# A change to a kernel

A Trainium2 kernel in raw Bass. Each change is traced through the code before it is run; then its result is given, and at the end why.

## The inputs

From the reference program:

~~~python
kernel_name = 'mk_decoder_preln_d1_seqx_r4_3a53ca'
~~~

The reference program's inputs, by name, type and shape:

~~~text
x: float32 [2, 1024, 256]
ctx_1024: float32 [2, 154, 256]
mask_BxS2_ik1: int32 [2, 154]
mask_1xSxS2_ik1: int32 [1, 1024, 154]
L0_attn_ln1_w: float32 [256]
L0_attn_ln1_b: float32 [256]
L0_attn_ln2_w: float32 [256]
L0_attn_ln2_b: float32 [256]
L0_attn_in_proj_w: float32 [1160, 256]
L0_attn_conv_w: float32 [640, 4]
L0_attn_conv_b: float32 [640]
L0_attn_dt_bias: float32 [8]
L0_attn_A_log: float32 [8]
L0_attn_D_param: float32 [8]
L0_attn_norm_w: float32 [512]
L0_attn_out_proj_w: float32 [256, 512]
L0_attn_fc_w: float32 [1024, 256]
L0_attn_fc_b: float32 [1024]
L0_attn_proj_w: float32 [256, 1024]
L0_attn_proj_b: float32 [256]
L0_xattn_Wq: float32 [256, 256]
L0_xattn_bq: float32 [256]
L0_xattn_Wk: float32 [256, 256]
L0_xattn_bk: float32 [256]
L0_xattn_Wv: float32 [256, 256]
L0_xattn_bv: float32 [256]
L0_xattn_Wo: float32 [256, 256]
L0_xattn_bo: float32 [256]
L0_ffn_Wg: float32 [256, 12]
L0_ffn_Wup: float32 [12, 256, 1024]
L0_ffn_bup: float32 [12, 1024]
L0_ffn_Wdown: float32 [12, 1024, 256]
L0_ffn_bdown: float32 [12, 256]
~~~

## The kernel

This version passes the check below. Parts that the changes do not touch are left out, as marked.

~~~python
TW = 128
def build(nc, t):
    import concourse.bass as bass
    from concourse import mybir
    from concourse.alu_op_type import AluOpType as ALU
    from contextlib import ExitStack, contextmanager
    F32, U32, I32 = mybir.dt.float32, mybir.dt.uint32, mybir.dt.int32
    ACT = mybir.ActivationFunctionType
    AX = mybir.AxisListType.X
    ds = bass.ds
    P = 128
    B, L, D = t["x"].shape
    NT = B * L // P
    TG = 4
    NG = NT // TG
    GPB = NG // B
    GW = TG * P
    KB = D // P
    DI = t["out_proj"].shape[0]
    IB = DI // P
    NH = 8
    HD = DI // NH
    NS = 64
    TAPS = 4
    XB = IB + 2
    F = t["fc"].shape[1]
    FB = F // P
    AH, DK = 16, 16
    S2 = t["ctxT"].shape[2]
    KT = S2 // 2
    E, _, H = t["Wup"].shape
    HB = H // P
    NTOK = B * L
    SUB = TW // P
    ROWS = NTOK + TW
    MT = 80
    RW = D + 1 + E
    EPS = 1e-5
    NEG = -3.4028234663852886e38
    with ExitStack() as ctx:
        def sb(name, shape, dt=F32):
            return ctx.enter_context(nc.sbuf_tensor(name, shape, dt))
        def sem(name):
            return ctx.enter_context(nc.semaphore(name))
        ps = ctx.enter_context(nc.psum_tensor("ps", [P, 8, 512], F32))
        X = sb("X", [P, NT, D])
        HR = sb("HR", [P, NT, D])
        consts = sb("consts", [P, 4, P])
        ident, upto, after, ones = (consts[:, i, :] for i in range(4))
# ... lines 50 to 56 left out
        EP = t["in_proj"].shape[1]
        win = r1[:, 0:KB * EP].rearrange("p (k e) -> p k e", k=KB)
        wout = r1[:, KB * EP:KB * EP + IB * D].rearrange("p (k d) -> p k d", k=IB)
# ... lines 60 to 74 left out
        CO = {"ln1w": 0, "ln1b": 2, "ln2w": 4, "ln2b": 6, "fcb": 8, "bq": 16, "bk": 18, "normw": 20,
              "convw": 24, "convb": 24 + XB * TAPS}
        RO = {"dtb": 0, "alog": 8, "dpar": 16, "projb": 16 + DI, "bo": 16 + DI + D, "bv": 16 + DI + 2 * D, "tri": 16 + DI + 3 * D,
              "tstart": 16 + DI + 3 * D + E * E}
        slots = nc.dram_tensor("slots", [E * ROWS, RW], F32, kind="Internal").ap()
        def col(name, i):
            return colv[:, CO[name] + i:CO[name] + i + 1]
# ... lines 82 to 89 left out
        nrm = sb("nrm", [P, TG, D])
# ... lines 91 to 98 left out
        SCR = 11136
        scr = sb("scr", [P, SCR])
        at = [0]
        def cut(n):
            at[0] += n
            assert at[0] <= SCR, at
            return scr[:, at[0] - n:at[0]]
# ... lines 106 to 112 left out
        aU = cut(NH * P).rearrange("p (h n) -> p h n", h=NH)
# ... lines 114 to 116 left out
        ygat = cut(TG * DI).rearrange("p (k n) -> p k n", k=TG)
# ... lines 118 to 124 left out
        yT = sb("yT", [P, IB, P])
        sq = sb("sq", [P, DI])
        mk = sb("mk", [P, S2])
        small = {n: sb("s_" + n, [P, TG, NH]) for n in
                 ("raw", "abs", "e", "w", "lw", "wm", "eq", "den", "q", "dt", "a")}
# ... lines 130 to 134 left out
        srs = sb("srs", [P, TG])
# ... lines 136 to 176 left out
        exp_in = [sem(f"exp_in{s}") for s in range(2)]
        acc_in, rows_out, pad_out, xt_in, acc_out = (sem(n) for n in ("acc_in", "rows_out", "pad_out", "xt_in", "acc_out"))
        dve_step = sem("dve_step")
        dve_pad, pool_pad, act_pad, pe_pad, sp_pad = (sem(n) for n in ("dve_pad", "pool_pad", "act_pad", "pe_pad", "sp_pad"))
        dve_names = ("ln_var n_ready nT_ready dt_abs dt_w a_ready conv_done xdt_ready gm_ready w_ready y1_ready "
                     "state_ready yg_ready rms_var h_done wout_ready "
                     "b_var b_n b_nT b_res "
                     "k_flat v_flat kv_ready c_var c_n c_nT c_q c_sc cx_ready c_out c_max "
                     "d_var d_n d_nT d_lg d_shift sel_ready pos_taken pos_ready cw_ready cnt_ready tab_ready xT_ready meta_ready y_sum y_ready aneg_in").split()
        pe_names = ("nT_ps dt_ps x_ps z_ps c_ps xT_ps bg_ps seg_ps off_ps st_ps y_ps yT_ps op_ps "
                    "b_nT_ps b_up_ps b_dn_ps k_ps v_ps c_nT_ps q_ps sc_ps pT_ps val_ps ctx_ps cxT_ps co_ps "
                    "d_nT_ps lg_ps pos_ps t_ps u_ps dn_ps").split()
        act_names = ("ln_std dt_e dt_lw x_ev x_act z_act c_exp xs_ready e_ready ss_ready rms_std yT_ready "
                     "b_std b_gel c_std p_ready pT_ready cxT_ready d_ln d_std d_exp d_gel aneg_exp").split()
        pool_names = "aU_ready xsD_ready xw_ready sdec_ready y1d_ready b_x c_sub rows_gone y_gone".split()
        S = {n: sem(n) for n in dve_names + pe_names + act_names + pool_names}
        def bank(i, n=512):
            return ps[:, i, 0:n]
        def heads(ap):
            return ap.rearrange("p (h n) -> p h n", h=NH)
        def over(ap, n):
            return ap.unsqueeze(2).to_broadcast([ap.shape[0], ap.shape[1], n])
        @contextmanager
        def batch_groups(eng):
            with eng.Fori(0, B) as b:
                with eng.Fori(0, GPB) as gi:
                    yield b, gi, eng.snap(b * GPB + gi)
        def pad_experts(eng, first):
            eng.wait_ge(S["cnt_ready"], 1 + 1)
            with eng.Fori(first, first + E // 2) as e:
                used = eng.value_load(tabc[0:1, ds(e, 1)], min_val=0, max_val=NTOK)
                for r in range(SUB):
                    eng.dma_start(slots[ds(e * ROWS + used + r * P, P), :], padrow).then_inc(pad_out, 16)
        def load_expert(eng, e, s):
            for dst, src in ((wup[s], t["Wup"].rearrange("e (k p) f -> e p k f", p=P)),
                             (wdn[s], t["Wdown"].rearrange("e (k p) d -> e p k d", p=P)),
                             (bup[s][:, :], t["bup"])):
                eng.dma_start(dst, src[ds(e, 1)].squeeze(0)).then_inc(exp_in[s], 16)
            eng.dma_start(bdn[s][:, :], t["bdown"][ds(e, 1)].squeeze(0).partition_broadcast(P)).then_inc(exp_in[s], 16)
        block = ctx.enter_context(nc.Block())
        @block.sync
        def _(sp):
# ... lines 219 to 237 left out
            assert len(att) == 8
            sp.wait_ge(S["h_done"], NT + 1)
            sp.wait_ge(S["b_dn_ps"], NT + 1)
            load_expert(sp, 0, 0)
# ... lines 242 to 250 left out
            def read_tile(k):
                at_row = sp.value_load(tiletab[0:1, ds(k, 1)], min_val=0, max_val=E * ROWS - TW)
                sp.wait_ge(S["t_ps"], k + 1)
                sp.wait_ge(S["meta_ready"], k + 1)
                sp.sem_inc(sp_pad, 1)
                sp.dma_start(xt, slots[ds(at_row, TW), :].rearrange("(r p) n -> p r n", p=P)).then_inc(xt_in, 16)
            def feed(e, s, another):
                first = sp.value_load(tab[0:1, ds(E + e, 1)], min_val=0, max_val=60)
                tiles = sp.value_load(tab[0:1, ds(e, 1)], min_val=1, max_val=NTOK // TW)
                read_tile(first + 1)
                if another:
                    sp.wait_ge(S["dn_ps"], first * SUB + 1)
                    sp.sem_inc(sp_pad, 1)
                    load_expert(sp, e + 1, 1 - s)
                with sp.Fori(1, tiles) as j:
                    read_tile(sp.snap(first + j) + 1)
# ... lines 267 to 273 left out
        def _(dve):
            n = [0]
            def c(ins):
                n[0] += 1
                ins.then_inc(dve_step, 1)
            def f():
                dve.wait_ge(dve_step, n[0])
            def restart():
                if n[0]:
                    f()
                dve.sem_clear(dve_step)
                n[0] = 0
            TT, TS, STT = dve.tensor_tensor, dve.tensor_scalar, dve.scalar_tensor_tensor
            def moments(a, m, st=st, mean=mean, var=var):
                s = slice(a, a + m)
                c(TT(la[:, s], st[:, s, 1], st[:, s, 4], ALU.add))
                c(TT(lb[:, s], st[:, s, 1], st[:, s, 4], ALU.subtract))
                c(TT(lc[:, s], st[:, s, 2], st[:, s, 5], ALU.add))
                f()
                c(TS(mean[:, s], la[:, s], 0.5, None, ALU.mult))
                c(STT(var[:, s], lb[:, s], 0.25, lb[:, s], ALU.mult, ALU.mult))
                c(TS(lc[:, s], lc[:, s], 1.0 / D, EPS, ALU.mult, ALU.add))
                f()
                return TT(var[:, s], lc[:, s], var[:, s], ALU.add)
# ... lines 298 to 305 left out
            moments(0, NT).then_inc(S["ln_var"], 1)
            dve.wait_ge(S["ln_std"], 1 + 1)
            c(dve.reciprocal(rstd[:, :], std[:, :]))
            restart()
# ... lines 310 to 319 left out
            dve.wait_ge(prm_in, 8 * 16)
            TS(aneg[:, :], rowv[:, RO["alog"]:RO["alog"] + NH], 80.0, None, ALU.min).then_inc(S["aneg_in"], 1)
            dve.wait_ge(S["aneg_exp"], 1 + 1)
            c(TS(aneg[:, :], aneg[:, :], -1.0, None, ALU.mult))
            for k in range(IB):
                ins = TS(wout[:, k, :], wout[:, k, :], col("normw", k), None, ALU.mult)
                c(ins) if k < IB - 1 else ins.then_inc(S["wout_ready"], 1)
            dve.wait_ge(S["ln_std"], 2 + 1)
            c(dve.reciprocal(rstd[:, :], std[:, :]))
            restart()
            sm = {k: v[:, :, :] for k, v in small.items()}
            with dve.Fori(0, B) as b:
                dve.memset(state[0:NS, :], 0.0).then_inc(S["state_ready"], 1)
                dve.memset(pre[:, :, 0:TAPS - 1], 0.0).then_inc(dve_step, 1)
                dve.wait_ge(dve_step, 1)
                dve.sem_clear(dve_step)
                with dve.Fori(0, GPB) as gi:
                    g = dve.snap(b * GPB + gi)
                    dve.wait_ge(S["nT_ps"], KB * g + 1)
                    for j in range(TG):
                        i = TG * g + j
                        ins = TS(nrm[:, j, :], HR[:, ds(i, 1), :].squeeze(1), mean[:, ds(i, 1)], rstd[:, ds(i, 1)],
                                 ALU.subtract, ALU.mult)
                        c(ins) if j < TG - 1 else ins.then_inc(S["n_ready"], 1)
                    for k in range(KB):
                        dve.wait_ge(S["nT_ps"], KB * g + k + 1 + 1)
                        TS(nT[:, k, :], bank(k), col("ln1w", k), col("ln1b", k), ALU.mult, ALU.add).then_inc(S["nT_ready"], 1)
                    dve.wait_ge(S["dt_ps"], g + 1 + 1)
                    c(TT(sm["raw"], bank(7, TG * NH).rearrange("p (j h) -> p j h", j=TG),
                         rowv[:, RO["dtb"]:RO["dtb"] + NH].unsqueeze(1).to_broadcast([P, TG, NH]), ALU.add))
                    f()
                    STT(sm["abs"], sm["raw"], -1.0, sm["raw"], ALU.mult, ALU.max).then_inc(S["dt_abs"], 1)
                    dve.wait_ge(S["dt_e"], g + 1 + 1)
                    TS(sm["w"], sm["e"], 1.0, None, ALU.add).then_inc(S["dt_w"], 1)
                    dve.wait_ge(S["dt_w"], g + 1 + 1)
# ... lines 355 to 364 left out
                    f()
                    dve.wait_ge(S["dt_lw"], g + 1 + 1)
                    c(TT(sm["q"], sm["q"], sm["lw"], ALU.mult))
                    f()
# ... lines 369 to 373 left out
                    f()
                    TS(sm["a"], sm["a"], -104.0, None, ALU.max).then_inc(S["a_ready"], 1)
                    for k in range(XB):
                        pp = P if k < IB else NS
                        dve.wait_ge(S["x_ev"], XB * g + k + 1 + 1)
                        for w in range(TAPS):
                            wc = colv[0:pp, CO["convw"] + k * TAPS + w:CO["convw"] + k * TAPS + w + 1]
# ... lines 381 to 390 left out
                    def before(j):
                        s = j % 2
                        i = TG * g + j
                        dve.wait_ge(S["xs_ready"], i + 1 + 1)
                        TT(heads(xdt[s]), heads(xs[s]), over(small["dt"][:, j, :], HD), ALU.mult).then_inc(S["xdt_ready"], 1)
                        dve.wait_ge(S["bg_ps"], i + 1 + 1)
                        c(dve.tensor_copy(bst[s], ps[:, 5, 0:NS]))
                        TT(gm[s], ps[:, 5, P:2 * P], upto, ALU.mult).then_inc(S["gm_ready"], 1)
                    def main(j):
                        s = j % 2
                        i = TG * g + j
                        dve.wait_ge(S["gm_ready"], i + 1 + 1)
                        dve.wait_ge(S["e_ready"], i + 1 + 1)
                        TT(wgt[s], wgt[s], gm[s].unsqueeze(1).to_broadcast([P, NH, P]), ALU.mult).then_inc(S["w_ready"], 1)
                        dve.wait_ge(S["off_ps"], i + 1 + 1)
                        dve.wait_ge(S["yg_ready"], i + 1)
                        TT(heads(y1), heads(bank(7)), over(cexp[:, 0, j, :], HD), ALU.mult).then_inc(S["y1_ready"], 1)
                        dve.wait_ge(S["sdec_ready"], i + 1 + 1)
                        dve.wait_ge(S["st_ps"], i + 1 + 1)
                        TT(state[0:NS, :], sdec[0:NS, :], ps[0:NS, 0, :], ALU.add).then_inc(S["state_ready"], 1)
                        dve.wait_ge(S["y_ps"], i + 1 + 1)
                        dve.wait_ge(S["y1d_ready"], i + 1 + 1)
                        c(TT(y1, bank(6), y1, ALU.add))
                        f()
                        TT(ygat[:, j, :], y1, zs[:, j, :], ALU.mult).then_inc(S["yg_ready"], 1)
                    dve.wait_ge(S["c_exp"], g + 1 + 1)
                    dve.wait_ge(S["z_act"], TG * g + TG + 1)
                    before(0)
                    for j in range(TG):
                        if j + 1 < TG:
                            before(j + 1)
                        main(j)
                    dve.wait_ge(S["ss_ready"], TG * g + TG + 1)
                    TS(sv[:, :], ss[:, :], 1.0 / DI, EPS, ALU.mult, ALU.add).then_inc(S["rms_var"], 1)
                    dve.wait_ge(S["rms_std"], g + 1 + 1)
                    c(dve.reciprocal(srs[:, :], sstd[:, :]))
                    f()
                    for j in range(TG):
                        i = TG * g + j
                        dve.wait_ge(S["op_ps"], i + 1 + 1)
                        hr = HR[:, ds(i, 1), :].squeeze(1)
                        STT(hr, ps[:, 6 * (j % 2), 0:D], srs[:, j:j + 1], hr, ALU.mult, ALU.add).then_inc(S["h_done"], 1)
                    restart()
            def mlp_norm(g):
                for j in range(TG):
                    c(dve.bn_stats(gst[:, j, :], HR[:, ds(TG * g + j, 1), :].squeeze(1)))
                f()
                moments(0, TG, gst, gmean, gvar).then_inc(S["b_var"], 1)
                dve.wait_ge(S["b_std"], g + 1 + 1)
                c(dve.reciprocal(grstd, gstd))
                f()
                dve.wait_ge(S["b_nT_ps"], KB * g + 1)
                for j in range(TG):
                    ins = TS(nrm[:, j, :], HR[:, ds(TG * g + j, 1), :].squeeze(1), gmean[:, j:j + 1], grstd[:, j:j + 1],
                             ALU.subtract, ALU.mult)
                    c(ins) if j < TG - 1 else ins.then_inc(S["b_n"], 1)
            def mlp_turned(g):
                for k in range(KB):
                    dve.wait_ge(S["b_nT_ps"], KB * g + k + 1 + 1)
                    TS(nT[:, k, :], bank(k), col("ln2w", k), col("ln2b", k), ALU.mult, ALU.add).then_inc(S["b_nT"], 1)
            def mlp_residual(g, j):
                i = TG * g + j
                hr = HR[:, ds(i, 1), :].squeeze(1)
                dve.wait_ge(S["b_dn_ps"], i + 1 + 1)
                c(TT(hr, hr, ps[:, 6 + j % 2, 0:D], ALU.add))
                f()
                TT(hr, hr, rowv[:, RO["projb"]:RO["projb"] + D], ALU.add).then_inc(S["b_res"], 1)
            def block_stats(g):
                dve.wait_ge(S["b_x"], TG * g + TG + 1)
                dve.sem_inc(dve_pad, 1)
                for j in range(TG):
                    i = TG * g + j
                    c(dve.bn_stats(st[:, ds(i, 1), :].squeeze(1), X[:, ds(i, 1), :].squeeze(1)))
            def mlp_group(g, following, done):
                if following is not None:
                    mlp_norm(following)
                if done is not None:
                    block_stats(done)
                for j in range(TG):
                    mlp_residual(g, j)
                    if j == 1 and following is not None:
                        mlp_turned(following)
                restart()
            dve.wait_ge(S["h_done"], NT + 1)
            mlp_norm(0)
            dve.wait_ge(att_in, 8 * 16)
# ... lines 477 to 511 left out
            def gate_rows(gg):
                dve.wait_ge(S["d_std"], gg + 1 + 1)
                dve.wait_ge(S["rows_gone"], gg + 1)
                dve.sem_inc(dve_pad, 1)
                c(dve.tensor_copy(rowx[:, :, D], tokid[:, ds(TG * gg, TG)]))
                for j in range(TG):
                    ins = TS(rowx[:, j, 0:D], X[:, ds(TG * gg + j, 1), :].squeeze(1), gmean[:, j:j + 1], grstd[:, j:j + 1],
                             ALU.subtract, ALU.mult)
                    c(ins) if j < TG - 1 else ins.then_inc(S["d_n"], 1)
            def gate_turned(gg, k):
                dve.wait_ge(S["d_nT_ps"], KB * gg + k + 1 + 1)
                dve.sem_inc(dve_pad, 1)
                dve.tensor_copy(nT[:, k, :], bank(0)).then_inc(S["d_nT"], 1)
            def gate_top(gg):
                dve.wait_ge(S["lg_ps"], gg + 1 + 1)
# ... lines 527 to 582 left out
            def att_norm(g, j):
                i = TG * g + j
                dve.wait_ge(S["c_nT_ps"], KB * g + 1)
                ins = TS(nrm[:, j, :], X[:, ds(i, 1), :].squeeze(1), mean[:, ds(i, 1)], rstd[:, ds(i, 1)],
                         ALU.subtract, ALU.mult)
                c(ins) if j < TG - 1 else ins.then_inc(S["c_n"], 1)
            def att_turned(g, k):
                dve.wait_ge(S["c_nT_ps"], KB * g + k + 1 + 1)
                dve.tensor_copy(nT[:, k, :], bank(0)).then_inc(S["c_nT"], 1)
            def att_query(g):
                for k in range(KB):
                    dve.wait_ge(S["q_ps"], KB * g + k + 1 + 1)
                    TS(qT[:, k, :], bank(2 + k), col("bq", k), 1.0 / DK ** 0.5, ALU.add, ALU.mult).then_inc(S["c_q"], 1)
# ... lines 596 to 610 left out
            def first_group(g):
                return isinstance(g, int) and g == 0
            def att_normalise(g, j):
                dve.wait_ge(S["ctx_ps"], TG * g + j + 1 + 1)
                dve.sem_inc(dve_pad, 1)
                acc = ps[:, 1, 0:AH * (DK + 1)].rearrange("p (h n) -> p h n", h=AH)
                c(dve.reciprocal(rsum[:, :], acc[:, :, DK]))
                f()
                TT(cx.rearrange("p (h n) -> p h n", h=AH), acc[:, :, 0:DK], over(rsum[:, :], DK), ALU.mult).then_inc(S["cx_ready"], 1)
            def att_output(g, j):
                i = TG * g + j
                xr = X[:, ds(i, 1), :].squeeze(1)
                dve.wait_ge(S["co_ps"], i + 1 + 1)
                c(TT(xr, xr, ps[:, 0, D:2 * D], ALU.add))
                f()
                TT(xr, xr, rowv[:, RO["bo"]:RO["bo"] + D], ALU.add).then_inc(S["c_out"], 1)
                dve.wait_ge(S["c_out"], i + 1 + 1)
                dve.sem_inc(dve_pad, 1)
                c(dve.bn_stats(gst[:, j, :], xr))
# ... lines 630 to 695 left out
            NK = NTOK // TW
# ... lines 697 to 730 left out
            def take_rows(k):
                dve.wait_ge(S["t_ps"], k + 1 + 1)
                dve.tensor_copy(xT, ps[:, 0, 0:KB * TW].rearrange("p (k n) -> p k n", k=KB)).then_inc(S["xT_ready"], 1)
            def take_meta(k):
                dve.tensor_copy(meta, xt[:, :, D:RW]).then_inc(S["meta_ready"], 1)
            take_rows(0)
            take_meta(0)
            with dve.Fori(0, E // 2) as ep:
                for s in range(2):
# ... lines 740 to 744 left out
                    with dve.Fori(0, tiles) as j:
# ... lines 746 to 748 left out
                        for r in range(SUB):
                            dve.wait_ge(S["y_gone"], SUB * k + 1)
                            dve.wait_ge(S["meta_ready"], k + 1 + 1)
                            dve.wait_ge(S["dn_ps"], SUB * k + r + 1 + 1)
# ... lines 753 to 759 left out
                        take_meta(k + 1)
        @block.scalar
        def _(act):
            A = act.activation
            for name in act_names:
                act.sem_inc(S[name], 1)
            for r in range(2):
                act.wait_ge(S["ln_var"], r + 1 + 1)
                A(std[:, :], var[:, :], ACT.Sqrt).then_inc(S["ln_std"], 1)
                if r == 0:
                    act.wait_ge(S["aneg_in"], 1 + 1)
                    A(aneg[:, :], aneg[:, :], ACT.Exp).then_inc(S["aneg_exp"], 1)
            with act.Fori(0, NG) as g:
                act.wait_ge(S["dt_abs"], g + 1 + 1)
                A(small["e"][:, :, :], small["abs"][:, :, :], ACT.Exp, scale=-1.0).then_inc(S["dt_e"], 1)
                act.wait_ge(S["dt_w"], g + 1 + 1)
                A(small["lw"][:, :, :], small["w"][:, :, :], ACT.Ln).then_inc(S["dt_lw"], 1)
                act.wait_ge(S["conv_done"], XB * g + 1)
                for k in range(XB):
                    pp = P if k < IB else NS
                    act.wait_ge(S["x_ps"], XB * g + k + 1 + 1)
                    A(pre[0:pp, k, TAPS - 1:TAPS - 1 + GW], ps[0:pp, k % 2, :], ACT.Copy).then_inc(S["x_ev"], 1)
                for j in range(TG):
                    act.wait_ge(S["z_ps"], TG * g + j + 1 + 1)
                    A(zs[:, j, :], bank(j % 2), ACT.Silu).then_inc(S["z_act"], 1)
                for k in range(XB):
                    pp = P if k < IB else NS
                    act.wait_ge(S["conv_done"], XB * g + k + 1 + 1)
                    A(xbc[0:pp, k, :], xbc[0:pp, k, :], ACT.Silu,
                      bias=colv[0:pp, CO["convb"] + k:CO["convb"] + k + 1]).then_inc(S["x_act"], 1)
                act.wait_ge(S["c_ps"], g + 1 + 1)
                A(cexp[:, :, :, :].rearrange("p a j h -> p (a j h)"), bank(7, 3 * TG * NH), ACT.Exp).then_inc(S["c_exp"], 1)
                def before(j):
                    s = j % 2
                    i = TG * g + j
                    act.wait_ge(S["xT_ps"], i + 1 + 1)
                    A(xs[s], bank(4), ACT.Copy).then_inc(S["xs_ready"], 1)
                    act.wait_ge(S["seg_ps"], i + 1 + 1)
                    A(wgt[s].rearrange("p (c h) n -> p c (h n)", c=2), ps[:, 2:4, :], ACT.Exp).then_inc(S["e_ready"], 1)
                def after_(j):
                    i = TG * g + j
                    act.wait_ge(S["yg_ready"], i + 1 + 1)
                    act.wait_ge(S["ss_ready"], i + 1)
                    A(sq[:, :], ygat[:, j, :], ACT.Square, accum_out=ss[:, j:j + 1]).then_inc(S["ss_ready"], 1)
                before(0)
                for j in range(TG):
                    if j + 1 < TG:
                        before(j + 1)
                    after_(j)
                act.wait_ge(S["rms_var"], g + 1 + 1)
                A(sstd[:, :], sv[:, :], ACT.Sqrt).then_inc(S["rms_std"], 1)
                for j in range(TG):
                    i = TG * g + j
                    act.wait_ge(S["yT_ps"], i + 1 + 1)
                    A(yT[:, :, :].rearrange("p k n -> p (k n)"), bank(1 + 6 * (j % 2)), ACT.Copy).then_inc(S["yT_ready"], 1)
            def mlp_std(g):
                act.wait_ge(S["b_var"], g + 1 + 1)
                act.sem_inc(act_pad, 1)
                A(gstd, gvar, ACT.Sqrt).then_inc(S["b_std"], 1)
            def mlp_hidden(g):
                act.wait_ge(S["b_dn_ps"], TG * g + 1)
                for m in range(FB):
                    act.wait_ge(S["b_up_ps"], FB * g + m + 1 + 1)
                    A(gT[:, m, :], bank(2 + m % 4), ACT.Gelu, bias=col("fcb", m)).then_inc(S["b_gel"], 1)
            mlp_std(0)
            with act.Fori(0, NG - 1) as g:
                mlp_hidden(g)
# ... lines 827 to 830 left out
            def att_exp(g, u):
                s = u % 2
                act.wait_ge(S["c_sub"], 16 * g + u + 1 + 1)
                act.sem_inc(act_pad, 1)
                A(pr[s], sc[s], ACT.Exp).then_inc(S["p_ready"], 1)
            def gate_std(gg):
                act.wait_ge(S["d_var"], gg + 1 + 1)
                act.sem_inc(act_pad, 1)
                A(gstd, gvar, ACT.Ln).then_inc(S["d_ln"], 1)
                act.wait_ge(S["d_ln"], gg + 1 + 1)
                act.sem_inc(act_pad, 1)
                A(grstd, gstd, ACT.Exp, scale=-0.5).then_inc(S["d_std"], 1)
            def gate_exp(gg):
                act.wait_ge(S["d_shift"], gg + 1 + 1)
                act.sem_inc(act_pad, 1)
                A(tex[:, :, :], tsh[:, :, :], ACT.Exp).then_inc(S["d_exp"], 1)
            def att_group(g, following, gated):
                for u in range(16):
                    act.wait_ge(S["pT_ps"], 16 * g + u + 1 + 1)
                    A(pT[u % 2][0:KT, :, :].rearrange("p (c h) n -> p c (h n)", c=2), ps[0:KT, 6:8, :], ACT.Copy).then_inc(S["pT_ready"], 1)
                    if u % 4 == 1 and u > 4:
                        att_turn(g, u // 4 - 1)
# ... lines 853 to 862 left out
            def att_turn(g, j):
                act.wait_ge(S["cxT_ps"], TG * g + j + 1 + 1)
                A(cxT.rearrange("p k n -> p (k n)"), ps[:, 0, 0:D], ACT.Copy).then_inc(S["cxT_ready"], 1)
            for u in range(2):
                att_exp(0, u)
# ... lines 868 to 875 left out
            def hidden(e, s, ep):
                first = act.value_load(tab[0:1, ds(E + e, 1)], min_val=0, max_val=60)
                tiles = act.value_load(tab[0:1, ds(e, 1)], min_val=1, max_val=NTOK // TW)
                act.wait_ge(exp_in[s], 4 * 16 * ep + 4 * 16)
                act.sem_inc(act_pad, 1)
                with act.Fori(0, tiles) as j:
                    k = act.snap(first + j)
                    act.wait_ge(S["dn_ps"], SUB * k + 1)
                    for m in range(HB):
                        act.wait_ge(S["u_ps"], HB * k + m + 1 + 1)
                        A(eT[:, m, :], bank(2 + m % 4, TW), ACT.Gelu, bias=bup[s][:, m:m + 1]).then_inc(S["d_gel"], 1)
            with act.Fori(0, E // 2) as ep:
                for s in range(2):
                    hidden(act.snap(2 * ep + s), s, ep)
        @block.gpsimd
        def _(pool):
            TT = pool.tensor_tensor
            for name in pool_names:
                pool.sem_inc(S[name], 1)
            with batch_groups(pool) as (b, _, g):
                def before(j):
                    s = j % 2
                    i = TG * g + j
                    if j == 0:
                        pool.wait_ge(S["a_ready"], g + 1 + 1)
                    pool.wait_ge(S["seg_ps"], i + 1)
                    TT(aU, upto.unsqueeze(1).to_broadcast([P, NH, P]), over(small["a"][:, j, :], P), ALU.mult).then_inc(S["aU_ready"], 1)
                    pool.wait_ge(S["xs_ready"], i + 1 + 1)
                    TT(xsD[s], xs[s], rowv[:, RO["dpar"]:RO["dpar"] + DI], ALU.mult).then_inc(S["xsD_ready"], 1)
                    if j == 0:
                        pool.wait_ge(S["c_exp"], g + 1 + 1)
                    pool.wait_ge(S["xdt_ready"], i + 1 + 1)
                    TT(heads(xw[s]), heads(xdt[s]), over(cexp[:, 1, j, :], HD), ALU.mult).then_inc(S["xw_ready"], 1)
                def main(j):
                    s = j % 2
                    i = TG * g + j
                    pool.wait_ge(S["state_ready"], i + b + 1 + 1)
                    pool.wait_ge(S["off_ps"], i + 1 + 1)
                    TT(heads(sdec[0:NS, :]), heads(state[0:NS, :]), over(cexp[0:NS, 2, j, :], HD), ALU.mult).then_inc(S["sdec_ready"], 1)
                    pool.wait_ge(S["y1_ready"], i + 1 + 1)
                    pool.wait_ge(S["xsD_ready"], i + 1 + 1)
                    TT(y1, y1, xsD[s], ALU.add).then_inc(S["y1d_ready"], 1)
                before(0)
                for j in range(TG):
# ... lines 920 to 922 left out
            with pool.Fori(0, NT) as i:
                pool.wait_ge(S["b_res"], i + 1 + 1)
                pool.sem_inc(pool_pad, 1)
                xr = X[:, ds(i, 1), :].squeeze(1)
                TT(xr, xr, HR[:, ds(i, 1), :].squeeze(1), ALU.add).then_inc(S["b_x"], 1)
            pool.wait_ge(S["kv_ready"], 1 + 1)
            def att_shift(g, u):
                s = u % 2
                pool.wait_ge(S["c_max"], 16 * g + u + 1 + 1)
                TT(sc[s], sc[s], over(smx[s][:, :], S2), ALU.subtract).then_inc(S["c_sub"], 1)
            def scatter(j, r):
                pool.indirect_dma_start(slots, bass.IndirectOffsetOnAxis(ap=posk[:, 3 * j + r:3 * j + r + 1], axis=0),
                                        rowx[:, j, :], None).then_inc(rows_out, 16)
            def scattered(gg):
                pool.wait_ge(rows_out, 3 * TG * 16 * gg + 3 * TG * 16)
                pool.sem_inc(S["rows_gone"], 1)
# ... lines 939 to 974 left out
                        pool.sem_inc(S["y_gone"], 1)
        @block.tensor
        def _(pe):
# ... lines 978 to 980 left out
            pe.wait_ge(prm_in, 8 * 16)
            def turn_group(ready, done, g, src=nrm):
                pe.wait_ge(S[ready], g + 1 + 1)
                for k in range(KB):
                    for j in range(TG):
                        ins = pe.transpose(ps[:, k, j * P:(j + 1) * P], src[:, j, k * P:(k + 1) * P], ident)
                    ins.then_inc(S[done], 1)
            pe.wait_ge(S["wout_ready"], 1 + 1)
            with batch_groups(pe) as (b, _, g):
                pe.wait_ge(S["h_done"], TG * g + 1)
                turn_group("n_ready", "nT_ps", g)
                pe.wait_ge(S["nT_ready"], KB * g + KB + 1)
# ... lines 993 to 997 left out
                for m in range(XB):
                    c0 = DI + (m * P if m < IB else DI + (m - IB) * NS)
                    w = P if m < IB else NS
                    if m >= 2:
                        pe.wait_ge(S["x_ev"], XB * g + m - 1 + 1)
                    for k in range(KB):
                        ins = mm(ps[0:w, m % 2, :], win[:, k, c0:c0 + w], nT[:, k, :], start=(k == 0), stop=(k == KB - 1))
                    ins.then_inc(S["x_ps"], 1)
                for j in range(TG):
                    if j < 2:
                        pe.wait_ge(S["x_ev"], XB * g + XB - 1 + j + 1)
                    else:
                        pe.wait_ge(S["z_act"], TG * g + j - 1 + 1)
                    for k in range(KB):
                        ins = mm(bank(j % 2), nT[:, k, j * P:(j + 1) * P], win[:, k, 0:DI], start=(k == 0), stop=(k == KB - 1))
                    ins.then_inc(S["z_ps"], 1)
                pe.wait_ge(S["a_ready"], g + 1 + 1)
                av = small["a"][:, :, :].rearrange("p j h -> p (j h)")
                for r, lhs in enumerate((upto, after, ones)):
                    ins = mm(ps[:, 7, r * TG * NH:(r + 1) * TG * NH], lhs, av, start=True, stop=True)
                ins.then_inc(S["c_ps"], 1)
                def before(j):
                    i = TG * g + j
                    tok = slice(j * P, (j + 1) * P)
                    if j == 0:
                        pe.wait_ge(S["x_act"], XB * g + XB + 1)
                    pe.wait_ge(S["xs_ready"], i + 1)
                    for k in range(IB):
                        ins = pe.transpose(ps[:, 4, k * P:(k + 1) * P], xbc[:, k, tok], ident)
                    ins.then_inc(S["xT_ps"], 1)
                    pe.wait_ge(S["gm_ready"], i + 1)
                    mm(ps[:, 5, P:2 * P], xbc[0:NS, IB, tok], xbc[0:NS, IB + 1, tok], start=True, stop=True)
                    pe.transpose(ps[:, 5, 0:NS], xbc[0:NS, IB, tok], ident[0:NS, 0:NS]).then_inc(S["bg_ps"], 1)
                    pe.wait_ge(S["aU_ready"], i + 1 + 1)
                    pe.wait_ge(S["e_ready"], i + 1)
                    for r in range(2):
                        ins = mm(bank(2 + r), after, aU[:, r * 4:(r + 1) * 4, :].rearrange("p h n -> p (h n)"), start=True, stop=True)
                    ins.then_inc(S["seg_ps"], 1)
                def main(j):
                    s = j % 2
                    i = TG * g + j
                    tok = slice(j * P, (j + 1) * P)
                    if j == 0:
                        pe.wait_ge(S["c_exp"], g + 1 + 1)
                        pe.wait_ge(S["z_act"], TG * g + TG + 1)
                    pe.wait_ge(S["y1_ready"], i + 1)
                    pe.wait_ge(S["state_ready"], i + b + 1 + 1)
                    mm(bank(7), xbc[0:NS, IB + 1, tok], state[0:NS, :], start=True, stop=True).then_inc(S["off_ps"], 1)
                    pe.wait_ge(S["xw_ready"], i + 1 + 1)
                    pe.wait_ge(S["gm_ready"], i + 1 + 1)
                    mm(ps[0:NS, 0, :], bst[s], xw[s], start=True, stop=True).then_inc(S["st_ps"], 1)
                    pe.wait_ge(S["yg_ready"], i + 1)
                    pe.wait_ge(S["w_ready"], i + 1 + 1)
                    for h in range(NH):
                        ins = mm(ps[:, 6, h * HD:(h + 1) * HD], wgt[s][:, h, :], xdt[s][:, h * HD:(h + 1) * HD], start=True, stop=True)
                    ins.then_inc(S["y_ps"], 1)
                before(0)
                for j in range(TG):
                    if j + 1 < TG:
                        before(j + 1)
                    main(j)
                pe.wait_ge(S["yg_ready"], TG * g + TG + 1)
                pe.wait_ge(S["state_ready"], TG * g + TG + b + 1 + 1)
                for j in range(TG):
                    i = TG * g + j
                    if j >= 2:
                        pe.wait_ge(S["h_done"], i - 1 + 1)
                    for k in range(IB):
                        ins = pe.transpose(ps[:, 1 + 6 * (j % 2), k * P:(k + 1) * P], ygat[:, j, k * P:(k + 1) * P], ident)
                    ins.then_inc(S["yT_ps"], 1)
                    pe.wait_ge(S["yT_ready"], i + 1 + 1)
                    for k in range(IB):
                        ins = mm(ps[:, 6 * (j % 2), 0:D], yT[:, k, :], wout[:, k, :], start=(k == 0), stop=(k == IB - 1))
                    ins.then_inc(S["op_ps"], 1)
            pe.wait_ge(att_in, 8 * 16)
            pe.wait_ge(S["h_done"], NT + 1)
            for m in range(KB):
                for k in range(KB):
                    ins = mm(ps[:, m, 0:B * S2], wk[:, k, m * P:(m + 1) * P], ctxT[:, k, :], start=(k == 0), stop=(k == KB - 1))
                ins.then_inc(S["k_ps"], 1)
            for kt in range(2):
                for b in range(B):
                    for k in range(KB):
                        c0 = b * S2 + kt * KT
                        ins = mm(ps[0:KT, 2 + kt * B + b, 0:D], ctxT[:, k, c0:c0 + KT], wv[:, k, :], start=(k == 0), stop=(k == KB - 1))
                    ins.then_inc(S["v_ps"], 1)
            pe.wait_ge(mlp_in, 2 * 16)
            def mlp_up(g):
                pe.wait_ge(S["b_nT"], KB * g + KB + 1)
                for m in range(FB):
                    pe.wait_ge(S["b_gel"], FB * g + max(m - 3, 0) + 1)
                    for k in range(KB):
                        ins = mm(bank(2 + m % 4), wfc[:, k, m * P:(m + 1) * P], nT[:, k, :], start=(k == 0), stop=(k == KB - 1))
                    ins.then_inc(S["b_up_ps"], 1)
            def mlp_down(g, j):
                pe.wait_ge(S["b_res"], TG * g + max(j - 1, 0) + 1)
                for m in range(FB):
                    if j == 0:
                        pe.wait_ge(S["b_gel"], FB * g + m + 1 + 1)
                    ins = mm(ps[:, 6 + j % 2, 0:D], gT[:, m, j * P:(j + 1) * P], wproj[:, m, :], start=(m == 0), stop=(m == FB - 1))
                ins.then_inc(S["b_dn_ps"], 1)
# ... lines 1099 to 1110 left out
            def gate_turn(gg, k):
                pe.wait_ge(S["d_n"], gg + 1 + 1)
                if k == 0:
                    pe.wait_ge(S["c_out"], TG * gg + TG + 1)
                else:
                    pe.wait_ge(S["d_nT"], KB * gg + k + 1)
                for j in range(TG):
                    ins = pe.transpose(ps[:, 0, j * P:(j + 1) * P], rowx[:, j, k * P:(k + 1) * P], ident)
                ins.then_inc(S["d_nT_ps"], 1)
            def gate_logits(gg):
                pe.wait_ge(S["d_nT"], KB * gg + KB + 1)
                for j in range(TG):
                    for k in range(KB):
                        ins = mm(ps[:, 0, j * E:(j + 1) * E], nT[:, k, j * P:(j + 1) * P], wg[:, k, :], start=(k == 0), stop=(k == KB - 1))
                ins.then_inc(S["lg_ps"], 1)
            def gate_slots(gg):
                pe.wait_ge(S["sel_ready"], gg + 1 + 1)
                own = sel.rearrange("p j n -> p (j n)")
                prior = csel.rearrange("p j n -> p (j n)")
                mm(ps[:, 0, 0:E], upto, own[:, 0:E], start=True, stop=True)
                mm(ps[:, 0, E:TG * E], upto, own[:, E:], start=True, stop=False)
                mm(ps[:, 0, E:TG * E], ones, prior[:, 0:(TG - 1) * E], start=False, stop=True)
                ins = mm(ps[:, 0, TG * E:(TG + 1) * E], ones, prior[:, (TG - 1) * E:], start=True, stop=True)
                ins.then_inc(S["pos_ps"], 1)
            def att_turn(g, k, gated=None):
                pe.wait_ge(S["c_n"], g + 1 + 1)
                if gated is not None:
                    pe.wait_ge(S["d_lg" if k == 0 else "pos_taken"], gated + 1 + 1)
                elif k == 1:
                    pe.wait_ge(S["c_nT" if g == 0 else "c_out"], 1 + 1)
                for j in range(TG):
                    ins = pe.transpose(ps[:, 0, j * P:(j + 1) * P], nrm[:, j, k * P:(k + 1) * P], ident)
                ins.then_inc(S["c_nT_ps"], 1)
            def att_query(g):
                pe.wait_ge(S["c_nT"], KB * g + KB + 1)
                for m in range(KB):
                    for k in range(KB):
                        ins = mm(bank(2 + m), wq[:, k, m * P:(m + 1) * P], nT[:, k, :], start=(k == 0), stop=(k == KB - 1))
                    ins.then_inc(S["q_ps"], 1)
            def att_scores(g, u):
                s, j, k, q = u % 2, u // 4, u % 4 // 2, u % 2
                if u < 2:
                    pe.wait_ge(S["c_q"], KB * g + KB + 1)
                if not (isinstance(g, int) and u < 2):
                    pe.wait_ge(S["c_sc"], 16 * g + u - 1 + 1)
                for r in range(2):
                    c0 = (4 * q + 2 * r) * S2
                    ins = mm(ps[:, 2 + 2 * s + r, 0:2 * S2], qT[:, k, j * P:(j + 1) * P],
                             kbd[:, k, ds(g // GPB, 1), c0:c0 + 2 * S2].squeeze(1), start=True, stop=True)
                ins.then_inc(S["sc_ps"], 1)
            def att_weights(g, u):
                s = u % 2
                pe.wait_ge(S["p_ready"], 16 * g + u + 1 + 1)
                pe.wait_ge(S["pT_ready"], 16 * g + u + 1)
                for h in range(4):
                    for kt in range(2):
                        w = 2 * h + kt
                        ins = pe.transpose(ps[0:KT, 6 + w // 4, (w % 4) * P:(w % 4 + 1) * P],
                                           pr[s][:, h, kt * KT:(kt + 1) * KT], ident)
                ins.then_inc(S["pT_ps"], 1)
            def att_values(g, u):
                s, j, q = u % 2, u // 4, u % 4
                pe.wait_ge(S["pT_ready"], 16 * g + u + 1 + 1)
                if q == 0:
                    pe.wait_ge(S["cx_ready"], TG * g + j + 1)
                for h in range(4):
                    hh = 4 * q + h
                    for kt in range(2):
                        ins = mm(ps[:, 1, hh * (DK + 1):(hh + 1) * (DK + 1)], pT[s][0:KT, 2 * h + kt, :],
                                 vone[0:KT, kt, ds(g // GPB, 1), hh, :].squeeze(1), start=(kt == 0), stop=(kt == 1))
                ins.then_inc(S["val_ps"], 1) if q < 3 else ins.then_inc(S["ctx_ps"], 1)
            def att_context(g, j, following, gated):
                i = TG * g + j
                if gated is not None and j == 1:
                    pe.wait_ge(S["pos_taken"], gated + 1 + 1)
                if following is not None and j < KB:
                    pe.wait_ge(S["c_nT"], KB * following + j + 1 + 1)
                pe.wait_ge(S["cx_ready"], i + 1 + 1)
                pe.wait_ge(S["c_out"], i + 1)
                for k in range(KB):
                    ins = pe.transpose(ps[:, 0, k * P:(k + 1) * P], cx[:, k * P:(k + 1) * P], ident)
                ins.then_inc(S["cxT_ps"], 1)
            def att_output(g, j):
                i = TG * g + j
                pe.wait_ge(S["cxT_ready"], i + 1 + 1)
                for k in range(KB):
                    ins = mm(ps[:, 0, D:2 * D], cxT[:, k, :], wo[:, k, :], start=(k == 0), stop=(k == KB - 1))
                ins.then_inc(S["co_ps"], 1)
# ... lines 1199 to 1248 left out
            def turn_tile(k):
                pe.wait_ge(xt_in, 16 * (k + 1))
                pe.wait_ge(S["xT_ready"], k + 1)
                for m in range(KB):
                    for r in range(SUB):
                        ins = pe.transpose(ps[:, 0, m * TW + r * P:m * TW + (r + 1) * P], xt[:, r, m * P:(m + 1) * P], ident)
                ins.then_inc(S["t_ps"], 1)
# ... lines 1256 to 1281 left out
def kernel(**inputs):
# ... lines 1283 to 1290 left out
    P = 128
    idx = np.arange(P)
    def cols(v):
        return v.reshape(-1, P).T
    def halves(v):
        out = np.zeros((P, v.shape[1]), v.dtype)
        out[:v.shape[0]] = v
        return out
# ... lines 1299 to 1327 left out
    t = {k: nc.dram_tensor("in_" + k, v.shape, mybir.dt.from_np(v.dtype), kind="ExternalInput").ap()
         for k, v in arrays.items()}
    t["out"] = nc.dram_tensor("out_x", (2048 + P, 256), mybir.dt.float32, kind="ExternalOutput").ap()
# ... lines 1331 to 1334 left out
~~~

## The check

Each version is built for the chip and then run in the instruction-level simulator with its race detector on. The run must end, and the outputs must be finite and agree with the reference within bounds. A version can fail by a data race, a semaphore race, a deadlock, NaN or inf, wrong values, a read of memory that it has not written, or a refusal by the build. The simulator fills memory that was never written with NaN and refuses most reads of bytes that still belong to an earlier tile. The race detector takes semaphore waits and drains, with what follows from them, as order. Queue order serves between TensorE's matmuls and transposes, except in the row-tile case below; on another engine it does not order a compute instruction's write after an earlier compute instruction's read, whatever the distance. It also counts as data races, when nothing orders them, two engines on one PSUM bank and 32-partition quadrant, reads included; two matmuls from different row tiles of one tiling mode into one bank and quadrant; and two Pool instructions in which different Q7 cores both read or both write the same 16 partitions, the cores being counted from each operand's start partition. A wait on an engine's compute instruction covers its earlier compute instructions. Most reads of SBUF or PSUM bytes last written under another tensor's name are refused, padding included.

## Change 1, to the kernel above

~~~diff
--- before.py
+++ after.py
@@ -186,9 +186,9 @@
         pe_names = ("nT_ps dt_ps x_ps z_ps c_ps xT_ps bg_ps seg_ps off_ps st_ps y_ps yT_ps op_ps "
                     "b_nT_ps b_up_ps b_dn_ps k_ps v_ps c_nT_ps q_ps sc_ps pT_ps val_ps ctx_ps cxT_ps co_ps "
                     "d_nT_ps lg_ps pos_ps t_ps u_ps dn_ps").split()
-        act_names = ("ln_std dt_e dt_lw x_ev x_act z_act c_exp xs_ready e_ready ss_ready rms_std yT_ready "
+        act_names = ("aU_ready op_ready ln_std dt_e dt_lw x_ev x_act z_act c_exp xs_ready e_ready ss_ready rms_std yT_ready "
                      "b_std b_gel c_std p_ready pT_ready cxT_ready d_ln d_std d_exp d_gel aneg_exp").split()
-        pool_names = "aU_ready xsD_ready xw_ready sdec_ready y1d_ready b_x c_sub rows_gone y_gone".split()
+        pool_names = "xsD_ready xw_ready sdec_ready y1d_ready b_x c_sub rows_gone y_gone".split()
         S = {n: sem(n) for n in dve_names + pe_names + act_names + pool_names}
         def bank(i, n=512):
             return ps[:, i, 0:n]
@@ -336,6 +336,8 @@
                 with dve.Fori(0, GPB) as gi:
                     g = dve.snap(b * GPB + gi)
                     dve.wait_ge(S["nT_ps"], KB * g + 1)
+                    dve.wait_ge(S["h_done"], TG * g + 1)
+                    dve.sem_inc(dve_pad, 1)
                     for j in range(TG):
                         i = TG * g + j
                         ins = TS(nrm[:, j, :], HR[:, ds(i, 1), :].squeeze(1), mean[:, ds(i, 1)], rstd[:, ds(i, 1)],
@@ -427,9 +429,9 @@
                     f()
                     for j in range(TG):
                         i = TG * g + j
-                        dve.wait_ge(S["op_ps"], i + 1 + 1)
+                        dve.wait_ge(S["op_ready"], i + 1 + 1)
                         hr = HR[:, ds(i, 1), :].squeeze(1)
-                        STT(hr, ps[:, 6 * (j % 2), 0:D], srs[:, j:j + 1], hr, ALU.mult, ALU.add).then_inc(S["h_done"], 1)
+                        STT(hr, nrm[:, j, :], srs[:, j:j + 1], hr, ALU.mult, ALU.add).then_inc(S["h_done"], 1)
                     restart()
             def mlp_norm(g):
                 for j in range(TG):
@@ -769,6 +771,12 @@
                 if r == 0:
                     act.wait_ge(S["aneg_in"], 1 + 1)
                     A(aneg[:, :], aneg[:, :], ACT.Exp).then_inc(S["aneg_exp"], 1)
+            def log_decays(g, j):
+                act.wait_ge(S["seg_ps"], TG * g + j + 1)
+                act.sem_inc(act_pad, 1)
+                for h in range(NH):
+                    ins = A(aU[:, h, :], upto, ACT.Copy, scale=small["a"][:, j, h:h + 1])
+                ins.then_inc(S["aU_ready"], 1)
             with act.Fori(0, NG) as g:
                 act.wait_ge(S["dt_abs"], g + 1 + 1)
                 A(small["e"][:, :, :], small["abs"][:, :, :], ACT.Exp, scale=-1.0).then_inc(S["dt_e"], 1)
@@ -782,6 +790,8 @@
                 for j in range(TG):
                     act.wait_ge(S["z_ps"], TG * g + j + 1 + 1)
                     A(zs[:, j, :], bank(j % 2), ACT.Silu).then_inc(S["z_act"], 1)
+                act.wait_ge(S["a_ready"], g + 1 + 1)
+                log_decays(g, 0)
                 for k in range(XB):
                     pp = P if k < IB else NS
                     act.wait_ge(S["conv_done"], XB * g + k + 1 + 1)
@@ -796,22 +806,32 @@
                     A(xs[s], bank(4), ACT.Copy).then_inc(S["xs_ready"], 1)
                     act.wait_ge(S["seg_ps"], i + 1 + 1)
                     A(wgt[s].rearrange("p (c h) n -> p c (h n)", c=2), ps[:, 2:4, :], ACT.Exp).then_inc(S["e_ready"], 1)
-                def after_(j):
+                def squares(j):
                     i = TG * g + j
                     act.wait_ge(S["yg_ready"], i + 1 + 1)
                     act.wait_ge(S["ss_ready"], i + 1)
                     A(sq[:, :], ygat[:, j, :], ACT.Square, accum_out=ss[:, j:j + 1]).then_inc(S["ss_ready"], 1)
+                def out_turned(j):
+                    act.wait_ge(S["yT_ps"], TG * g + j + 1 + 1)
+                    A(yT[:, :, :].rearrange("p k n -> p (k n)"), bank(1), ACT.Copy).then_inc(S["yT_ready"], 1)
+                def out_kept(j):
+                    act.wait_ge(S["op_ps"], TG * g + j + 1 + 1)
+                    A(nrm[:, j, :], ps[:, 1, 0:D], ACT.Copy).then_inc(S["op_ready"], 1)
                 before(0)
+                log_decays(g, 1)
                 for j in range(TG):
                     if j + 1 < TG:
                         before(j + 1)
-                    after_(j)
+                    if j + 2 < TG:
+                        log_decays(g, j + 2)
+                    if j > 0:
+                        out_turned(j - 1)
+                        out_kept(j - 1)
+                    squares(j)
+                out_turned(TG - 1)
                 act.wait_ge(S["rms_var"], g + 1 + 1)
                 A(sstd[:, :], sv[:, :], ACT.Sqrt).then_inc(S["rms_std"], 1)
-                for j in range(TG):
-                    i = TG * g + j
-                    act.wait_ge(S["yT_ps"], i + 1 + 1)
-                    A(yT[:, :, :].rearrange("p k n -> p (k n)"), bank(1 + 6 * (j % 2)), ACT.Copy).then_inc(S["yT_ready"], 1)
+                out_kept(TG - 1)
             def mlp_std(g):
                 act.wait_ge(S["b_var"], g + 1 + 1)
                 act.sem_inc(act_pad, 1)
@@ -896,10 +916,6 @@
                 def before(j):
                     s = j % 2
                     i = TG * g + j
-                    if j == 0:
-                        pool.wait_ge(S["a_ready"], g + 1 + 1)
-                    pool.wait_ge(S["seg_ps"], i + 1)
-                    TT(aU, upto.unsqueeze(1).to_broadcast([P, NH, P]), over(small["a"][:, j, :], P), ALU.mult).then_inc(S["aU_ready"], 1)
                     pool.wait_ge(S["xs_ready"], i + 1 + 1)
                     TT(xsD[s], xs[s], rowv[:, RO["dpar"]:RO["dpar"] + DI], ALU.mult).then_inc(S["xsD_ready"], 1)
                     if j == 0:
@@ -1051,24 +1067,30 @@
                     for h in range(NH):
                         ins = mm(ps[:, 6, h * HD:(h + 1) * HD], wgt[s][:, h, :], xdt[s][:, h * HD:(h + 1) * HD], start=True, stop=True)
                     ins.then_inc(S["y_ps"], 1)
+                def out_turn(j):
+                    i = TG * g + j
+                    pe.wait_ge(S["yg_ready"], i + 1 + 1)
+                    pe.wait_ge(S["op_ready"], i + 1)
+                    for k in range(IB):
+                        ins = pe.transpose(ps[:, 1, k * P:(k + 1) * P], ygat[:, j, k * P:(k + 1) * P], ident)
+                    ins.then_inc(S["yT_ps"], 1)
+                def out_project(j):
+                    pe.wait_ge(S["yT_ready"], TG * g + j + 1 + 1)
+                    for k in range(IB):
+                        ins = mm(ps[:, 1, 0:D], yT[:, k, :], wout[:, k, :], start=(k == 0), stop=(k == IB - 1))
+                    ins.then_inc(S["op_ps"], 1)
                 before(0)
                 for j in range(TG):
                     if j + 1 < TG:
                         before(j + 1)
+                    if j > 0:
+                        out_turn(j - 1)
                     main(j)
-                pe.wait_ge(S["yg_ready"], TG * g + TG + 1)
+                    if j > 0:
+                        out_project(j - 1)
+                out_turn(TG - 1)
+                out_project(TG - 1)
                 pe.wait_ge(S["state_ready"], TG * g + TG + b + 1 + 1)
-                for j in range(TG):
-                    i = TG * g + j
-                    if j >= 2:
-                        pe.wait_ge(S["h_done"], i - 1 + 1)
-                    for k in range(IB):
-                        ins = pe.transpose(ps[:, 1 + 6 * (j % 2), k * P:(k + 1) * P], ygat[:, j, k * P:(k + 1) * P], ident)
-                    ins.then_inc(S["yT_ps"], 1)
-                    pe.wait_ge(S["yT_ready"], i + 1 + 1)
-                    for k in range(IB):
-                        ins = mm(ps[:, 6 * (j % 2), 0:D], yT[:, k, :], wout[:, k, :], start=(k == 0), stop=(k == IB - 1))
-                    ins.then_inc(S["op_ps"], 1)
             pe.wait_ge(att_in, 8 * 16)
             pe.wait_ge(S["h_done"], NT + 1)
             for m in range(KB):
~~~

### Trace

1. The hunks in order.
- Names: `aU_ready` moves from `pool_names` to `act_names`; `op_ready` is new.
- DVE group head: a new wait on `h_done` and a `dve_pad` increment, before `nrm` is written.
- DVE residual: waits `op_ready` and reads `nrm[:, j, :]` instead of bank 0 or 6.
- ACT: new `log_decays` writes `aU`, reading `upto` and `small["a"]`.
- ACT group: waits `a_ready`, then runs `log_decays(g, 0)` before the `x_act` loop.
- ACT scan: `squares`, `out_turned` (bank 1 to `yT`) and `out_kept` (bank 1 to `nrm`) are interleaved.
- Pool `before`: loses the `aU` product and the `a_ready` and `seg_ps` waits.
- PE: `out_turn` and `out_project` enter the scan loop, both on bank 1; the tail loop goes.

2. Initial counts. ACT runs `for name in act_names: act.sem_inc(S[name], 1)`, so `aU_ready` and `op_ready` start at 1. After tile i each holds i+2. PE waits `aU_ready` at i+2, which is this tile; `op_ready` at i+1 in `out_turn`, the previous tile. DVE waits `op_ready` at i+2. The initial increments for DVE and PE names are in left-out lines; the printed offsets of existing waits need value 1. One semaphore is added to roughly 140, under the 256 on the core, of which some are reserved.

3. Operands of `A(aU[:, h, :], upto, ACT.Copy, scale=small["a"][:, j, h:h+1])`. Input and output are [128,128] in SBUF; scale is [128,1]. The Trainium skill's ScalarE page gives scale as an immediate or a per-partition pointer, with `scale * in + bias`. Product of 0/1 with `a` equals the former Pool product. DVE's STT has two SBUF inputs, both starting at partition 0, with a [P,1] scalar. `out_kept` copies [128,256] from PSUM into fp32 SBUF; legal.

4. Who writes what ACT newly reads? `small["a"]` comes from DVE under `a_ready`, and ACT waits g+2. `upto` is constant; ACT has passed `z_ps`, which PE issues after `prm_in` and after using `ident` of the same `consts`. DVE's `a_ready` also follows its `prm_in` wait. The exact load of `consts` is left out, but ACT is ordered behind both users' waits.

5. Can `aU` be overwritten while PE reads it? `log_decays(g, j)` waits `seg_ps` at TG*g+j+1. For g=0, j=0 that is 1, already met. For j=1 it is 2, so tile 0's segment matmuls are complete. For g=1, j=0 it is 5, so tile 3 is complete. The eight writes end in one increment, and a wait on it covers the earlier seven. Ordered.

6. Does moving `aU` onto ACT make a cycle? ACT order for g=0: `log_decays(0)`, x_act, c_exp, `before(0)`, `log_decays(1)`, then j=0: `before(1)`, `log_decays(2)`, `squares(0)`; j=1: `before(2)`, `log_decays(3)`, `out_turned(0)`, `out_kept(0)`, `squares(1)`; j=2: `before(3)`, `out_turned(1)`, `out_kept(1)`, `squares(2)`; j=3: `out_turned(2)`, `out_kept(2)`, `squares(3)`. Each `before(j)` waits seg j, which needs aU j: issued already in every case. `log_decays(3)` waits seg 2, already met by `before(2)`. The `a_ready` wait precedes x_act, while DVE raises `a_ready` before its convolution and after `dt_lw`, which ACT gave earlier. No cycle.

7. PE against ACT at j=1. PE runs `before(2)`, `out_turn(0)`, `main(1)`, `out_project(0)`. `out_turn(0)` needs yg 0 and `op_ready` 1. `main(1)` needs xw 1, state 0, w 1 and yg 0. w 1 needs e 1, given in ACT's j=0. DVE reaches `main(1)` after its `before(2)`, which needs xs 2, given by ACT before it stops at `out_turned(0)`. So `out_kept(0)` at `op_ps` 2 is released, then `squares(1)`. At j=3 PE's `out_turn(2)` waits `op_ready` 3, raised by `out_kept(1)`. After the loop `out_turn(3)` waits 4, raised by `out_kept(2)`; ACT does `squares(3)`, `out_turned(3)`. `rms_var` needs `ss_ready` 5, met. `out_kept(3)` follows `op_ps` 5. DVE then takes `op_ready` 2 to 5. It closes.

8. Bank 1 within the group. z tile 3 sits in bank 1; PE's `main(0)` waits `z_act` TG*g+5, before `out_turn(0)`. Transposes of tile j follow `op_ready` of j-1, so ACT's copy is finished. ACT reads after `yT_ps`; PE's matmuls wait `yT_ready`; ACT reads again after `op_ps`. No other scan access touches bank 1: bank 4, 5, 2–3, 7, 0 and 6 serve the rest. Each tile's projection matmuls (k over IB) run start to stop with nothing else in the bank between.

9. Group edge on banks. Next group's `turn_group` writes banks 0 and 1 after `h_done` TG*g+1, and h_done follows `op_ready`, so ACT has left bank 1. State reads of bank 0 by DVE precede h_done. Bank 7's `off_ps` read precedes `yg_ready`. After the loop PE waits `h_done` NT+1 before `k_ps`.

10. `yT` has one slot. `out_turned(j)` overwrites it after `out_kept(j-1)` waited `op_ps` of j-1, so PE has read it. For the next group, `out_kept(3)` does the same.

11. `nrm` now has two uses. ACT writes it at `out_kept(0)`; PE's transposes of it are earlier than the PE instruction behind `op_ps`, so covered. DVE's own normalised writes led to those transposes. DVE reads after `op_ready`. The next group's DVE write comes after its own earlier reads, where queue order is no order: `dve.wait_ge(S["h_done"], TG * g + 1)` supplies it (5 for g=1). After the last group, `dve.wait_ge(S["h_done"], NT + 1)` precedes `mlp_norm(0)`. Any left-out scan use of `nrm` is not visible.

12. Pool lost two waits; did they order its other work? `xsD[s]` for tile 2 overwrites what Pool read in `main(0)`. The remaining wait is `xs_ready` of tile 2; ACT issued that copy after `squares(0)`, which waited yg 0, and DVE's yg 0 waited `y1d_ready` 0. Ordered. `xw[s]` of tile 2 follows `xdt_ready` 2, after DVE waited `st_ps` 0. At a group edge, `xs_ready` follows `squares(3)`. The first Pool read of `rowv` follows `xs_ready`, hence PE's and DVE's `prm_in`.

13. Other overwrites. ACT's `xs[s]` tile 2 against Pool's read of tile 0: the same y1d chain. `ygat` next group against PE: through `op_ready`; against ACT's Square: through `ss_ready`. `small["a"]` next group against ACT's scale reads: `log_decays(3)` precedes `squares(3)`, which DVE waits for. `sstd`, `ss` and `srs` keep their `rms_var`/`rms_std`/`h_done` chain.

14. Values. The projected row is scaled by `srs` after copying, as before; the copy is fp32. `nrm[:, j, :]` has the D columns of tile j, matched to HR tile i.

15. No fault is found. The riskiest access is the reuse of `nrm` across groups, closed by the new DVE `h_done` wait; next is Pool's `xsD` rewrite, closed by the chain through `squares`. The remaining risk lies in left-out lines. The forecast is a pass.

Verdict before the run: it passes the check (chance of passing: 91 in 100).

### Result

The version passed the check.

## Why change 1 passed

A near version failed with a data race:

~~~text
RaceCondition: Single-core race (core 0)
WRITE(nrm) without proper synchronization with prior op READ(nrm) which is DVE instruction #153, but this WRITE is only synchronized with DVE instructions through #152.
[cut]
~~~

From that version to this one:

~~~diff
--- before.py
+++ after.py
@@ -337,4 +337,6 @@
                     g = dve.snap(b * GPB + gi)
                     dve.wait_ge(S["nT_ps"], KB * g + 1)
+                    dve.wait_ge(S["h_done"], TG * g + 1)
+                    dve.sem_inc(dve_pad, 1)
                     for j in range(TG):
                         i = TG * g + j
~~~

The weak place is `nrm`. After this change DVE reads it in `STT(hr, nrm[:, j, :], srs[:, j:j + 1], hr, ...)` and rewrites it at the head of the next group. Both are DVE instructions, and by the stated check, queue order on that engine does not order a write after an earlier read.

`restart()` does not help. Its `f()` waits on `dve_step`, but these reads increment `h_done`. The other head wait, `nT_ps` at `KB * g + 1`, only shows that the previous group's transposes ended, long before the residual.

`dve.wait_ge(S["h_done"], TG * g + 1)` supplies the order. With the initial value 1, group 1 waits for 5, which all four residuals of group 0 raise.

The near version lacks that wait and the `dve_pad` increment. Its message names a write of `nrm` against a DVE read #153, with order only through #152. Likely #152 is the reciprocal into `srs`, the last instruction that `f()` covers, and #153 the first residual; the message does not name them.

The bank 1 and `yT` hand-offs hold through `op_ready`, `yT_ps`, `yT_ready` and `op_ps`. The simulator run settles nothing about the chip.

The trace in hindsight. The forecast was right. Step 11 decided it: it names the `nrm` rewrite after DVE's own reads and the `h_done` wait, 5 for group 1, and the near version's message confirms that pair of accesses. The "roughly 140" semaphores of step 2 is an estimate: the printed names give 112 in `S`, 13 others declared, and `prm_in`, `att_in` and `mlp_in`, 128 in all; left-out ones may add to it. Steps 2, 4 and 11 rested partly on left-out lines: the initial increments, the load of `consts`, and unseen uses of `nrm`. The pass settles these for the checker. Recounted, steps 5 and 7 hold: seg 5 at group 1, `op_ready` 3 and 4, `ss_ready` 5.

To carry over. When a change makes a Vector engine read a buffer that the same engine rewrites in the next loop trip, find between the two that engine's own wait on a semaphore that the reading instruction itself, or a later compute instruction on that engine, increments, or its wait on something another engine issued after waiting for such an increment, or an explicit drain of that engine. A step counter that skips the last readers does not cover them.
